# Skill-expert feed-forward, then layer norm and routed ternary expert feed-forward

A Trainium2 kernel in raw Bass, and a series of changes to it. Each change is traced through the code, then its result is given.

The kernel runs a gated feed-forward with a shared and per-batch chosen skill experts, normalises the result, then applies a ternary feed-forward with one shared and eight routed experts. The second stage is a list `UNITS` of sixteen entries: four shared, four dense (experts in pairs on the last batch) and eight tile units of tokens sorted by expert through DRAM. For each unit the tensor engine runs `first_layer` and `second_layer`, the scalar engine `silu`, and the vector engine takes the product out of `ps_y`, into `x_tok` for shared and dense units and into `y_sb` for tiles. Tile results go back to DRAM, are gathered by the GpSimd queue and are added to `x_tok` by `finish`, after which the sync engine stores `x_tok` by batches. The semaphores `z_done`, `silu_done`, `y_done` and `y_taken` order the units, and `out_ready` and `out_stored` order the stores.

## The inputs

The reference program's inputs, by name, type and shape:

~~~text
x: float32 [8, 256, 128]
cond_8: float32 [8, 8]
L0_cond_skill_gate: float32 [8, 128, 512]
L0_cond_skill_up: float32 [8, 128, 512]
L0_cond_skill_down: float32 [8, 512, 128]
L0_cond_shared_gate: float32 [128, 512]
L0_cond_shared_up: float32 [128, 512]
L0_cond_shared_down: float32 [512, 128]
L0_ffn_shared_w1: float32 [256, 128]
L0_ffn_shared_w2: float32 [128, 256]
L0_ffn_expert_w1: float32 [8, 256, 128]
L0_ffn_expert_w2: float32 [8, 128, 256]
L0_ffn_router_w: float32 [8, 128]
L0_ffn_ln_gamma: float32 [128]
L0_ffn_ln_beta: float32 [128]
~~~

## The kernel

This version passes the check below. Parts that the changes do not touch are left out, as marked.

~~~python
from contextlib import ExitStack
import concourse.bass as bass
from concourse import mybir
P = 128
ALU = mybir.AluOpType
ACT = mybir.ActivationFunctionType
F32 = mybir.dt.float32
F16 = mybir.dt.float16
U32 = mybir.dt.uint32
AX = mybir.AxisListType.X
WS = 256.0
LN_EPS = 1e-5
MIN_SCALE = 1e-5
def span(start, size):
    return slice(start, start + size) if isinstance(start, int) else bass.ds(start, size)
def moe_adaln_ffn(nc, x, cond, g_w, u_w, d_w, sg_w, su_w, sd_w, fs1, fs2, fe1, fe2, router, gamma, beta, out):
    B, S, D = x.shape
    E, _, I = g_w.shape
    NE, F, _ = fe1.shape
    assert (B, S, D, E, I, NE, F) == (8, 256, P, 8, 512, 8, 256)
    T = B * S
    BT = 2 * S
    NB = T // BT
    NT = BT // P
    NJ = S // P
    W = 3 * I
    SH = E
    NF = NE + 1
    FC = F // P
    K2 = 2
    F2_DVE = 6
    DOWN_LAG = 3
    SHQ = 2 * B
    NQ = SHQ + 4 * B
    PARTS = [(0, NT), (NT, NT), (2 * NT, NT), (3 * NT, NJ), (3 * NT + NJ, NJ)]
    TT = NB * NT
    NG = 2
    G0 = [0, 2 * NT]
    GN = [2 * NT, NT + NJ]
    GP = [2, 4]
    GT = [n + NE - 1 for n in GN]
    DN = TT - NJ
    TILE_UNITS = [(0, 0, 4), (0, 4, 4), (0, 8, 4), (0, 12, 3), (1, 0, 4), (1, 4, 3), (1, 7, 3), (1, 10, 3)]
    assert all(sum(n for g, _, n in TILE_UNITS if g == h) == GT[h] for h in range(NG))
    ND0 = 1
    UNITS = ([("shared", n) for n in range(NB)] + [("dense", d) for d in range(ND0)]
             + [("tiles", j) for j in range(len(TILE_UNITS))] + [("dense", d) for d in range(ND0, NE // 2)])
    T0 = UNITS.index(("tiles", 0))
    T1 = T0 + len(TILE_UNITS)
    LAST_SHARED = UNITS.index(("shared", NB - 1))
    SPLITS = [u for u, (kind, _) in enumerate(UNITS) if kind != "dense"]
    RING = [u for u in SPLITS if u != LAST_SHARED]
    sorted_dram = [nc.dram_tensor(f"sorted_scratch{g}", (GT[g] * P, D), F32, kind="Internal").ap() for g in range(NG)]
    routed_dram = [nc.dram_tensor(f"routed_scratch{g}", (GT[g] * P, D), F32, kind="Internal").ap() for g in range(NG)]
    with ExitStack() as ctx:
        def sb(name, shape, dt=F32):
            return ctx.enter_context(nc.sbuf_tensor(name, shape, dt))
        def sem(name):
            return ctx.enter_context(nc.semaphore(name))
        ident = sb("ident", [P, P])
        zeros = sb("zeros", [P, P])
        earlier = sb("earlier", [P, P], F16)
        ones = sb("ones", [P, P], F16)
        below_e = sb("below_e", [P, NE, NE])
        tile_start = sb("tile_start", [P, NE, GN[0]])
        tile_no = sb("tile_no", [P, GT[0], NE])
        rank_desc = sb("rank_desc", [P, NT, NE])
        neg_half = sb("neg_half", [P, NT])
        cond_sb = sb("cond_sb", [P, B, E])
# ... lines 70 to 80 left out
        SH_SLOT = 4
        SLOTS = [3] + [e // 2 + 1 if e % 2 else e // 2 - 1 for e in range(1, E)]
# ... lines 83 to 150 left out
        def bank(name):
            return ctx.enter_context(nc.psum_tensor(name, [P, 512], F32))
# ... lines 153 to 232 left out
        y_done = sem("y_done")
        y_taken = sem("y_taken")
        dense_step = sem("dense_step")
        gates_done = sem("gates_done")
# ... lines 237 to 239 left out
        prob_done = sem("prob_done")
        out_ready = sem("out_ready")
        out_stored = sem("out_stored")
        block = ctx.enter_context(nc.Block())
        def w_cols(e, part, col):
            return span(e * (2 * W) + (part * W + col), P)
        def raw_cols(slot, part):
            return region[:, span(slot * W + part * I, I)]
        def raw_down(slot):
            return raw_cols(slot, 2).rearrange("p (c d) -> p c d", d=D)
        def w_hi(e, col, size):
            return span(e * (2 * W) + col, size)
        def w_lo(e, col, size):
            return span(e * (2 * W) + (W + col), size)
        def spread(ap, n):
            return ap.unsqueeze(2).broadcast_to([P, ap.shape[1], n])
        def over_rows(ap, n):
            return ap.unsqueeze(1).broadcast_to([P, n, ap.shape[1]])
        def alo_of(Q):
            return (alo_pool, Q + 1) if Q < SHQ else (alo_dve, Q - SHQ + 1)
        def part_cols(part):
            first, tiles = PARTS[part]
            return [(first + t, slice((first + t) % NT * P, ((first + t) % NT + 1) * P)) for t in range(tiles)]
        def unit_rows(j):
            _, first, tiles = TILE_UNITS[j]
            return slice(first * P, (first + tiles) * P)
        def group_units(g):
            return [j for j, (h, _, _) in enumerate(TILE_UNITS) if h == g]
        def hx_of(u):
            return hx_last if u == LAST_SHARED or UNITS[u][0] == "dense" else hx16[RING.index(u) % 2]
        def split_no(u):
            return SPLITS.index(u if UNITS[u][0] != "dense" else LAST_SHARED)
        @block.sync
        def _(sp):
            def load_x(n):
                sp.dma_start(x_tok[:, n * BT:(n + 1) * BT].rearrange("p (b r) -> p b r", b=2),
                             x[2 * n:2 * n + 2].rearrange("b (p j) d -> p b (j d)", j=NJ)).then_inc(x_in[n], 16)
            def load_expert(e):
                slot, done = SLOTS[e], expert_in[e % 2]
                if e >= 2:
                    sp.wait_ge(done, 48 * (e // 2))
                users = [at for at in range(e) if SLOTS[at] == slot]
                if slot == SH_SLOT or users:
                    sp.wait_ge(wlo_done, max(users[-1] + 2, 3) if users else 1)
                sp.dma_start(raw_cols(slot, 0), g_w[e]).then_inc(done, 16)
                sp.dma_start(raw_cols(slot, 1), u_w[e]).then_inc(done, 16)
                sp.dma_start(raw_down(slot), d_w[e].rearrange("(c p) d -> p c d", p=P)).then_inc(done, 16)
            load_x(0)
            sp.dma_start(raw_cols(SH_SLOT, 1), su_w).then_inc(shared_in[1], 16)
            load_expert(0)
            load_x(1)
            sp.dma_start(raw_down(SH_SLOT), sd_w.rearrange("(c p) d -> p c d", p=P)).then_inc(shared_in[2], 16)
            load_x(2)
            load_x(3)
            load_expert(1)
            sp.dma_start(router_sb[:, :], router).then_inc(small_in, 16)
            sp.dma_start(gamma_sb[:, :], gamma.rearrange("(p a) -> p a", a=1)).then_inc(small_in, 16)
            sp.dma_start(beta_sb[:, :], beta.rearrange("(p a) -> p a", a=1)).then_inc(small_in, 16)
            for e in range(2, E):
                load_expert(e)
                if e == 3:
                    sp.dma_start(f1_raw[:, 0:F].rearrange("p (c d) -> p c d", d=D),
                                 fs1.rearrange("(c p) d -> p c d", p=P)).then_inc(ffn_in, 16)
                    sp.dma_start(f2_raw[:, 0:F], fs2).then_inc(ffn_in, 16)
                if e == 4:
                    sp.dma_start(f1_raw[:, F:].rearrange("p (c d) -> p c d", d=D),
                                 fe1.rearrange("e (c p) d -> p (e c) d", p=P)).then_inc(ffn_in, 16)
                if e == 6:
                    sp.dma_start(f2_raw[:, F:].rearrange("p (e f) -> p e f", f=F),
                                 fe2.rearrange("e d f -> d e f")).then_inc(ffn_in, 16)
            sp.wait_ge(const_done, 1)
            for g in range(NG):
                sp.dma_start(sorted_dram[g].rearrange("(i p) d -> p i d", p=P),
                             over_rows(zeros[:, :], GT[g])).then_inc(cleared, 16)
            sp.wait_ge(wlo_done, E + 1)
            for f in range(NF):
                sp.wait_ge(tern_done, f + 1)
                for c in range(FC):
                    cols = slice(f * F + c * P, f * F + (c + 1) * P)
                    sp.dma_start(tern1T[:, cols], tern1[:, cols], transpose=True).then_inc(tern_in[f > 0], 16)
            for j, (g, _, n) in enumerate(TILE_UNITS):
                sp.wait_ge(scattered[g], 16 * GN[g])
                if j >= 4:
                    sp.wait_ge(ht_done, j - 3)
                sp.dma_start(hs_sb[j % 4][:, 0:n, :],
                             sorted_dram[g][unit_rows(j)].rearrange("(i p) d -> p i d", p=P)).then_inc(hs_in[j % 4], 16)
            def store(first, n, count):
                sp.wait_ge(out_ready, count)
                sp.dma_start(out[first:first + n].rearrange("b (p j) d -> p b (j d)", j=NJ),
                             x_tok[:, first * S:(first + n) * S].rearrange("p (b r) -> p b r", b=n)
                             ).then_inc(out_stored, 16)
            store(0, 2, 1)
            store(2, 2, 2)
            store(B - 1, 1, 3)
            store(4, 2, 4)
            store(B - 2, 1, 5)
            sp.wait_ge(out_stored, 16 * 5)
        @block.tensor
        def _(pe):
            def gate_up(Q, e):
                half, batch = Q % 2, Q // 2 if Q < SHQ else (Q - SHQ) // 4
                xs = slice(batch * S, (batch + 1) * S)
                for bank_, base, used, done in ((ps_gate[half], 0, gelu_done, gate_done),
                                                (ps_up[half], I, prod_done, gu_done)):
                    if Q >= 2:
                        pe.wait_ge(used, Q - 1)
                    if Q == 0:
                        pe.wait_ge(shared_split, 1 + base // I)
                    for m in range(2):
                        col = base + (2 * half + m) * P
                        dst = bank_[:, m * S:(m + 1) * S]
                        pe.matmul(dst, w16[:, w_cols(e, 0, col)], x16[:, 0, xs], start=True, stop=False)
                        pe.matmul(dst, w16[:, w_cols(e, 0, col)], x16[:, 1, xs], start=False, stop=False)
                        last = pe.matmul(dst, w16[:, w_cols(e, 1, col)], x16[:, 0, xs], start=False, stop=True)
                    last.then_inc(done, 1)
            def down(Q, e):
                if Q < SHQ:
                    batch, first, final = Q // 2, Q % 2 == 0, Q % 2 == 1
                    if first and batch >= 2:
                        pe.wait_ge(out_taken, batch - 1)
                    if Q == 0:
                        pe.wait_ge(wlo_done, 1)
                else:
                    batch, first, final = (Q - SHQ) // 4, Q % 4 == 0, Q % 4 == 3
                    if first:
                        pe.wait_ge(out_taken, B + batch - 1)
                alo, count = alo_of(Q)
                pe.wait_ge(alo, count)
                dst = ps_out[batch % 2][:, 0:S]
                for m in range(2):
# ... lines 370 to 375 left out
            def x_transpose(n):
                pe.wait_ge(x_in[n], 16)
                if n >= 2:
                    pe.wait_ge(xlo_done, n - 1)
                for t in range(NT):
                    last = pe.transpose(x_bank[n][:, t * P:(t + 1) * P],
                                        x_tok[:, (n * NT + t) * P:(n * NT + t + 1) * P], ident[:, :])
                last.then_inc(xt_done, 1)
            def to_tokens(part):
                first, tiles = PARTS[part]
                pe.wait_ge(out_taken, B + (first + tiles) // NJ)
                if part >= 1:
                    pe.wait_ge(norm_done, min(part, 3))
                for _, cols in part_cols(part):
                    last = pe.transpose(t1_bank[part][:, cols], c_sb[:, cols], ident[:, :])
                last.then_inc(t1_done, 1)
            def to_features(part, bank_free, count):
                pe.wait_ge(norm_done, part + 1)
                pe.wait_ge(bank_free, count)
                for t, cols in part_cols(part):
                    last = pe.transpose(t2_bank[part][:, cols], norm[:, t, :], ident[:, :])
                last.then_inc(t2_done, 1)
            def logits(part):
                at = PARTS[part][0] % NT * P
                pe.wait_ge(h_done, part + 1)
                for i, (t, _) in enumerate(part_cols(part)):
                    last = pe.matmul(t2_bank[part][:, at + i * NE:at + (i + 1) * NE], h_all[:, t * P:(t + 1) * P],
                                     routerT[:, :], start=True, stop=True)
                last.then_inc(logits_done, 1)
            def second_weights(k, bank_, bank_free, count):
                pe.wait_ge(bank_free, count)
                for f in range(2 * k, min(2 * k + 2, NF)):
                    if f < F2_DVE:
                        pe.wait_ge(wq_dve, f + 1)
                    else:
                        pe.wait_ge(wq_pool, f - F2_DVE + 1)
                    for c in range(FC):
# ... lines 413 to 415 left out
            def ranks(g):
                pe.wait_ge(chosen_done, GP[g])
                wide = (GN[g] + 1) * NE
                picks = chosen_e[g][:, :, :].rearrange("p t e -> p (t e)")
                pe.matmul(ps_b[:, 0:wide], earlier[:, :], picks, start=True, stop=False)
                for s in range(1, GN[g] + 1):
                    last = pe.matmul(ps_b[:, s * NE:wide], ones[:, :], picks[:, 0:wide - s * NE], start=False,
                                     stop=s == GN[g])
                last.then_inc(rank_done, 1)
            def chosen(m):
                at = (m // 2) * 8 + m % 2
                return pe.value_load(top_i[0:1, at:at + 1], min_val=0, max_val=E - 1)
# ... lines 428 to 465 left out
            def sorted_T(j):
                n = TILE_UNITS[j][2]
                pe.wait_ge(hs_in[j % 4], 16 * (j // 4 + 1))
                if j >= 2:
                    pe.wait_ge(ht_taken, j - 1)
                elif j == 1:
                    pe.wait_ge(w2_done, 5)
                else:
                    pe.wait_ge(norm_done, len(PARTS))
                for t in range(n):
                    last = pe.transpose(ps_hT[j % 2][:, t * P:(t + 1) * P], hs_sb[j % 4][:, t, :], ident[:, :])
                last.then_inc(ht_done, 1)
            tile_experts = {}
            def experts_of(j):
                g, first, n = TILE_UNITS[j]
                pe.wait_ge(tiles_ready, g + 1)
                _, tile_experts[j] = nc.values_load_multi_w_load_instructions(
                    tile_e[g][0:1, first:first + n], engines=[mybir.EngineType.PE], min_val=1, max_val=NE,
                    bass_reorder=False)
            def first_layer(u):
                kind, at = UNITS[u]
                hx = hx_of(u)
                pe.wait_ge(hx_done, split_no(u) + 1)
                if kind == "shared":
                    pe.wait_ge(tern_in[0], 16 * FC)
                else:
                    pe.wait_ge(tern_in[1], 16 * FC * NE)
                for k in range(2):
                    if u == 0:
                        pe.wait_ge((gelu_done, prod_done)[k], NQ - 1)
                    else:
                        pe.wait_ge(silu_done, 2 * u + k - 1)
                    if kind == "shared":
                        for part in range(2):
                            last = pe.matmul(ps_z[k][:, :], tern1T[:, k * P:(k + 1) * P], hx[:, part, :],
                                             start=part == 0, stop=part == 1)
                    elif kind == "dense":
                        f = 2 * at + k + 1
                        for c in range(FC):
                            for part in range(2):
                                last = pe.matmul(ps_z[k][:, c * S:(c + 1) * S],
                                                 tern1T[:, f * F + c * P:f * F + (c + 1) * P], hx[:, part, S:2 * S],
                                                 start=part == 0, stop=part == 1)
                    else:
                        for t in range(2 * k, min(2 * k + 2, TILE_UNITS[at][2])):
                            for c in range(FC):
                                w = tern1T[:, bass.ds(tile_experts[at][t] * F + c * P, P)]
                                col = (t % 2) * F + c * P
                                for part in range(2):
                                    last = pe.matmul(ps_z[k][:, col:col + P], w, hx[:, part, t * P:(t + 1) * P],
                                                     start=part == 0, stop=part == 1)
                    last.then_inc(z_done, 1)
            def second_layer(u):
                kind, at = UNITS[u]
                pe.wait_ge(w2_done, 1 if kind == "shared" else 5)
                if u < 2:
                    pe.wait_ge((gelu_done, prod_done)[u], NQ)
                else:
                    pe.wait_ge(y_taken, u - 1)
                pe.wait_ge(silu_done, 2 * u + 2)
                for t in range(TILE_UNITS[at][2] if kind == "tiles" else NT):
                    for c in range(FC):
                        if kind == "shared":
                            s = s_sb[(2 * u + c) % 4][:, t * P:(t + 1) * P]
                            w = w2q[:, c * P:(c + 1) * P]
                        elif kind == "dense":
                            s = s_sb[(2 * u + t // NJ) % 4][:, c * S + t % NJ * P:c * S + (t % NJ + 1) * P]
                            f = 2 * at + t // NJ + 1
                            w = w2q[:, f * F + c * P:f * F + (c + 1) * P]
                        else:
                            col = (t % 2) * F + c * P
                            s = s_sb[(2 * u + t // 2) % 4][:, col:col + P]
                            w = w2q[:, bass.ds(tile_experts[at][t] * F + c * P, P)]
                        last = pe.matmul(ps_y[u % 2][:, t * P:(t + 1) * P], s, w, start=c == 0, stop=c == FC - 1)
                last.then_inc(y_done, 1)
            first_layer(0)
            down(NQ - 3, experts[NQ - 3])
            to_features(2, w2_done, 4)
            to_tokens(3)
            down(NQ - 2, experts[NQ - 2])
            first_layer(1)
            logits(2)
            down(NQ - 1, experts[NQ - 1])
            second_layer(0)
            to_features(3, ldif_done, 3)
            to_tokens(4)
            second_weights(4, ps_hT[1], out_taken, 2 * B)
            first_layer(2)
            logits(3)
            second_layer(1)
            to_features(4, norm_done, 4)
            ranks(1)
            second_layer(2)
            logits(4)
            experts_of(0)
            first_layer(3)
            first_layer(4)
            second_layer(3)
            for u in range(4, T0 - 1):
                first_layer(u + 1)
                second_layer(u)
            sorted_T(0)
            second_layer(T0 - 1)
            sorted_T(1)
            for j in range(len(TILE_UNITS)):
                first_layer(T0 + j)
                if j + 1 < len(TILE_UNITS):
                    experts_of(j + 1)
                if j + 2 < len(TILE_UNITS):
                    sorted_T(j + 2)
                if j >= 1:
                    second_layer(T0 + j - 1)
            for u in range(T1, len(UNITS)):
                first_layer(u)
                second_layer(u - 1)
            second_layer(len(UNITS) - 1)
        @block.scalar
        def _(act):
            act.dma_start(raw_cols(SH_SLOT, 0), sg_w).then_inc(shared_in[0], 16)
            act.dma_start(cond_sb[:, :, :].rearrange("p b e -> p (b e)"),
                          cond.rearrange("b e -> (b e)").partition_broadcast(P)).then_inc(cond_in, 16)
            act.wait_ge(const_step, 3)
            act.activation(shift[:, :], neg_half[:, :], ACT.Gelu_apprx_tanh)
            def shared_hi(part):
                act.wait_ge(shared_in[part], 16)
                act.activation(w16[:, w_hi(SH, part * I, I)], raw_cols(SH_SLOT, part), ACT.Copy,
                               scale=WS).then_inc(whi_done, 1)
            def x_hi(n):
                act.wait_ge(xt_done, n + 1)
                act.activation(x16[:, 0, n * BT:(n + 1) * BT], x_bank[n][:, :], ACT.Copy).then_inc(xhi_done, 1)
            def expert_hi(e, slot, part, done, loads):
                act.wait_ge(expert_in[done], loads)
                act.activation(w16[:, w_hi(e, part * I, I)], raw_cols(slot, part), ACT.Copy,
                               scale=WS).then_inc(whi_done, 1)
            def gelu(Q):
                act.wait_ge(gate_done, Q + 1)
                if Q >= 2:
                    act.wait_ge(prod_done, Q - 1)
                act.activation(g_sb[:, Q % 2, :], ps_gate[Q % 2][:, :], ACT.Gelu_apprx_tanh,
                               scale=1.0 / WS).then_inc(gelu_done, 1)
            def act_part_hi(Q):
                act.wait_ge(prod_done, Q + 1)
                if Q >= 4:
                    act.wait_ge(down_done, Q - 3)
                act.activation(a16[:, Q % 4, 0, :], a_sb[:, Q % 2, :], ACT.Copy).then_inc(ahi_done, 1)
# ... lines 611 to 634 left out
            def abs_sums(f):
                if f >= 1:
                    act.wait_ge(abs_done, f)
                for c in range(FC):
                    act.activation(abs_junk[:, c * P:(c + 1) * P], f1_raw[:, (f * FC + c) * P:(f * FC + c + 1) * P],
                                   ACT.Abs, scale=1.0 / D, accum_out=sums[:, 3 * f + c:3 * f + c + 1])
                act.activation(abs_junk[:, F:2 * F], f2_raw[:, f * F:(f + 1) * F], ACT.Abs, scale=1.0 / F,
                               accum_out=sums[:, 3 * f + FC:3 * f + FC + 1]).then_inc(abs_done, 1)
            def second_weights(k, bank_):
                cols = slice(2 * k * F, min(2 * k + 2, NF) * F)
                act.wait_ge(w2t_done, k + 1)
                act.activation(w2q[:, cols], bank_[:, 0:cols.stop - cols.start], ACT.Copy).then_inc(w2_done, 1)
            def normalise(part):
                act.wait_ge(rstd_done, part + 1)
                for t, cols in part_cols(part):
                    last = act.activation(norm[:, t, :], t1_bank[part][:, cols], ACT.Identity,
                                          bias=shift[:, t % NT:t % NT + 1], scale=rstd[:, t % NT:t % NT + 1])
                last.then_inc(norm_done, 1)
            def features(part):
                first, tiles = PARTS[part]
                act.wait_ge(t2_done, part + 1)
                act.activation(h_all[:, first * P:(first + tiles) * P],
                               t2_bank[part][:, first % NT * P:(first % NT + tiles) * P], ACT.Identity, bias=beta_sb[:, :],
                               scale=gamma_sb[:, :]).then_inc(h_done, 1)
            act.wait_ge(small_in, 48)
# ... lines 660 to 685 left out
            def sorted_features(j):
                n = TILE_UNITS[j][2] * P
                act.wait_ge(ht_done, j + 1)
                if j >= 2:
                    act.wait_ge(hx_done, split_no(UNITS.index(("tiles", j - 2))) + 1)
                act.activation(hsT[j % 2][:, 0:n], ps_hT[j % 2][:, 0:n], ACT.Identity, bias=beta_sb[:, :],
                               scale=gamma_sb[:, :]).then_inc(ht_taken, 1)
            def silu(u):
                kind, at = UNITS[u]
                if u >= 2:
                    act.wait_ge(y_done, u - 1)
                if kind == "tiles":
                    g, first, n = TILE_UNITS[at]
                    act.wait_ge(tile_scales, g + 1)
                for k in range(2):
                    dst = s_sb[(2 * u + k) % 4]
                    act.wait_ge(z_done, 2 * u + k + 1)
                    if kind == "shared":
                        last = act.activation(dst[:, :], ps_z[k][:, :], ACT.Silu, scale=scales[:, k:k + 1])
                    elif kind == "dense":
                        for c in range(FC):
                            f = 2 * at + k + 1
                            last = act.activation(dst[:, c * S:(c + 1) * S], ps_z[k][:, c * S:(c + 1) * S], ACT.Silu,
                                                  scale=scales[:, 3 * f + c:3 * f + c + 1])
                    else:
                        for t in range(2 * k, min(2 * k + 2, n)):
                            for c in range(FC):
                                col = (t % 2) * F + c * P
                                last = act.activation(dst[:, col:col + P], ps_z[k][:, col:col + P], ACT.Silu,
                                                      scale=tile_scale[g][:, c, first + t:first + t + 1])
                    last.then_inc(silu_done, 1)
            def store_routed(j):
                g, _, n = TILE_UNITS[j]
                act.wait_ge(y_taken, UNITS.index(("tiles", j)) + 1)
                act.dma_start(routed_dram[g][unit_rows(j)].rearrange("(i p) d -> p i d", p=P),
                              y_sb[j % 2][:, 0:n, :]).then_inc(y_stored[j % 2], 16)
            act_part_hi(NQ - 1)
            act.wait_ge(thr_done, NF)
            silu(0)
            features(2)
            normalise(3)
            silu(1)
            features(3)
            second_weights(4, ps_hT[1])
            normalise(4)
            silu(2)
            features(4)
            silu(3)
            silu(4)
            act.wait_ge(ldif_done, len(PARTS))
            act.activation(lth[:, :, :], ldif[:, :, :], ACT.Tanh, scale=0.5).then_inc(gate_tanh, 1)
            for u in range(5, T0):
                silu(u)
            sorted_features(0)
            sorted_features(1)
            for j in range(len(TILE_UNITS)):
                silu(T0 + j)
                if j + 2 < len(TILE_UNITS):
                    sorted_features(j + 2)
                if j >= 1:
                    store_routed(j - 1)
            for u in range(T1, len(UNITS)):
                silu(u)
                if u == T1:
                    store_routed(len(TILE_UNITS) - 1)
            if T1 == len(UNITS):
                store_routed(len(TILE_UNITS) - 1)
        @block.vector
        def _(dve):
            def weight_lo(e, slot, part):
                return dve.scalar_tensor_tensor(out=w16[:, w_lo(e, part * I, I)], in0=raw_cols(slot, part),
                                                scalar=WS, in1=w16[:, w_hi(e, part * I, I)],
                                                op0=ALU.mult, op1=ALU.subtract)
            def x_lo(n):
                dve.wait_ge(xhi_done, n + 1)
                dve.tensor_tensor(x16[:, 1, n * BT:(n + 1) * BT], x_bank[n][:, :], x16[:, 0, n * BT:(n + 1) * BT],
                                  ALU.subtract).then_inc(xlo_done, 1)
            for part in range(2):
                dve.wait_ge(whi_done, part + 1)
                weight_lo(SH, SH_SLOT, part).then_inc(shared_split, 1)
# ... lines 766 to 774 left out
            def product(Q, weight):
                dve.wait_ge(gelu_done, Q + 1)
                dve.wait_ge(gu_done, Q + 1)
                if Q >= 2:
                    alo, count = alo_of(Q - 2)
                    dve.wait_ge(alo, count)
                dve.scalar_tensor_tensor(out=a_sb[:, Q % 2, :], in0=g_sb[:, Q % 2, :], scalar=weight,
                                         in1=ps_up[Q % 2][:, :], op0=ALU.mult, op1=ALU.mult).then_inc(prod_done, 1)
            def act_part_lo(Q):
                dve.wait_ge(ahi_done, Q + 1)
                dve.wait_ge(down_done, Q - 3)
                dve.tensor_tensor(a16[:, Q % 4, 1, :], a_sb[:, Q % 2, :], a16[:, Q % 4, 0, :],
                                  ALU.subtract).then_inc(alo_dve, 1)
            def take_shared(b):
                dve.wait_ge(down_done, 2 * b + 2)
                dve.tensor_scalar(shared[:, b * S:(b + 1) * S], ps_out[b % 2][:, 0:S], 1.0 / (WS * WS), None,
                                  ALU.mult).then_inc(out_taken, 1)
# ... lines 792 to 823 left out
            def take_batch(b):
                n = b // 2
                dve.wait_ge(down_done, SHQ + 4 * b + 4)
                if b % 2 == 0 and n >= 1:
                    dve.wait_ge(t1_done, n)
                dve.scalar_tensor_tensor(out=c_sb[:, (b % 2) * S:(b % 2 + 1) * S], in0=ps_out[b % 2][:, 0:S],
                                         scalar=1.0 / (WS * WS), in1=shared[:, b * S:(b + 1) * S],
                                         op0=ALU.mult, op1=ALU.add).then_inc(out_taken, 1)
            def statistics(part):
                first, tiles = PARTS[part]
                cols = slice(first % NT, first % NT + tiles)
                dve.wait_ge(t1_done, part + 1)
                for t, at in part_cols(part):
# ... lines 837 to 847 left out
            def choose(part):
# ... lines 849 to 852 left out
                if first >= DN:
                    picks = dense_e[:, :, :]
                else:
                    g = int(first >= G0[1])
                    picks = chosen_e[g][:, first - G0[g]:first - G0[g] + n, :]
# ... lines 858 to 869 left out
            SS = 10
# ... lines 871 to 896 left out
            def tile_tables(g):
# ... lines 898 to 914 left out
                for c in range(FC):
                    last = dve.tensor_reduce(tile_scale[g][:, c, :], tile_sc[:, c, 0:tiles, :], AX, ALU.add)
                last.then_inc(tile_scales, 1)
            def split(u):
                kind, at = UNITS[u]
                dst, no = hx_of(u), split_no(u)
                if kind == "shared":
                    n, src = BT, h_all[:, at * BT:(at + 1) * BT]
                    dve.wait_ge(h_done, len(PARTS) if u == LAST_SHARED else at + 1)
                else:
                    n = TILE_UNITS[at][2] * P
                    src = hsT[at % 2][:, 0:n]
                    dve.wait_ge(ht_taken, at + 1)
                if u in RING and RING.index(u) >= 2:
                    dve.wait_ge(z_done, 2 * RING[RING.index(u) - 2] + 2)
                dve.tensor_copy(dst[:, 0, 0:n], src).then_inc(hx_hi, 1)
                dve.wait_ge(hx_hi, no + 1)
                dve.tensor_tensor(dst[:, 1, 0:n], src, dst[:, 0, 0:n], ALU.subtract).then_inc(hx_done, 1)
            def add_shared(u):
                n = UNITS[u][1]
                mine = x_tok[:, n * BT:(n + 1) * BT]
                dve.wait_ge(y_done, u + 1)
                dve.tensor_tensor(mine, ps_y[u % 2][:, :], mine, ALU.add).then_inc(y_taken, 1)
            def take_routed(u):
                j = UNITS[u][1]
                n = TILE_UNITS[j][2]
                dve.wait_ge(y_done, u + 1)
                if j >= 2:
                    dve.wait_ge(y_stored[j % 2], 16 * (j // 2))
                dve.tensor_copy(y_sb[j % 2][:, 0:n, :].rearrange("p i d -> p (i d)"),
                                ps_y[u % 2][:, 0:n * P]).then_inc(y_taken, 1)
            def add_dense(u):
                d = UNITS[u][1]
                dve.wait_ge(gates_done, 1)
                dve.wait_ge(y_done, u + 1)
                dve.wait_ge(y_taken, u)
                for k in range(2):
                    for t in range(NJ):
                        mine = x_tok[:, (DN + t) * P:(DN + t + 1) * P]
                        y = ps_y[u % 2][:, (k * NJ + t) * P:(k * NJ + t + 1) * P]
                        last = dve.scalar_tensor_tensor(out=mine, in0=y, scalar=gate[:, t, 2 * d + k:2 * d + k + 1],
                                                        in1=mine, op0=ALU.mult, op1=ALU.add)
                    if k == 0:
                        last.then_inc(dense_step, 1)
                        dve.wait_ge(dense_step, d + 1)
                last.then_inc(y_taken, 1)
            def round_second(f):
                two = slice(3 * f + FC, 3 * f + 3)
# ... lines 963 to 972 left out
            for Q in range(SHQ, NQ):
# ... lines 974 to 996 left out
                if (i, q) in seconds:
                    round_second(seconds.index((i, q)))
            act_part_lo(NQ - 1)
            statistics(3)
# ... lines 1001 to 1011 left out
            choose(4)
            add_shared(3)
            dve.wait_ge(gate_tanh, 1)
            dve.tensor_scalar(lden[:, :, :], lth[:, :, :], -1.0, 1.0, ALU.mult, ALU.add).then_inc(gstep, 1)
            dve.wait_ge(gstep, 1)
            dve.reciprocal(lden[:, :, :], lden[:, :, :]).then_inc(gstep, 1)
            dve.wait_ge(gstep, 2)
            dve.scalar_tensor_tensor(out=lex[:, :, :], in0=lth[:, :, :], scalar=1.0, in1=lden[:, :, :],
                                     op0=ALU.add, op1=ALU.mult).then_inc(gstep, 1)
            dve.wait_ge(gstep, 3)
            dve.tensor_reduce(lsum[:, :], lex[:, :, :], AX, ALU.add).then_inc(gstep, 1)
            dve.wait_ge(gstep, 4)
            dve.reciprocal(prob[:, :], lsum[:, :]).then_inc(prob_done, 1)
            dve.wait_ge(prob_done, 1)
            dve.wait_ge(chosen_done, len(PARTS))
            dve.tensor_tensor(gate[:, :, :], dense_e[:, :, :], spread(prob[:, DN:TT], NE),
                              ALU.mult).then_inc(gates_done, 1)
            def finish(g, first, last_tile):
                dve.wait_ge(gathered[g], 16 * GN[g])
                for t in range(first, last_tile):
                    mine = x_tok[:, t * P:(t + 1) * P]
                    last = dve.scalar_tensor_tensor(out=mine, in0=routed[:, t, :], scalar=prob[:, t:t + 1], in1=mine,
                                                    op0=ALU.mult, op1=ALU.add)
                last.then_inc(out_ready, 1)
            for u in range(4, T0 - 1):
                add_dense(u)
            split(T0)
            add_dense(T0 - 1)
            split(T0 + 1)
            for j in range(len(TILE_UNITS)):
                if j + 2 < len(TILE_UNITS):
                    split(T0 + j + 2)
                take_routed(T0 + j)
            if T1 < len(UNITS):
                add_dense(T1)
            finish(0, 0, NT)
            finish(0, NT, 2 * NT)
            for u in range(T1 + 1, len(UNITS)):
                add_dense(u)
            dve.wait_ge(y_taken, len(UNITS))
            dve.sem_inc(out_ready, 1)
            finish(1, 2 * NT, 3 * NT)
            finish(1, 3 * NT, DN)
        @block.gpsimd
        def _(pool):
            pool.memset(ident[:, :], 0.0).then_inc(const_step, 1)
            pool.wait_ge(const_step, 1)
            pool.affine_select(out=ident[:, :], in_=ident[:, :], compare_op=ALU.not_equal, fill=1.0, base=0,
                               pattern=[[-1, P]], channel_multiplier=1).then_inc(const_step, 1)
            pool.wait_ge(const_step, 2)
            for e in range(NE):
                pool.memset(rank_desc[:, :, e], float(NE - e))
            pool.memset(neg_half[:, :], -0.5).then_inc(const_step, 1)
            pool.memset(zeros[:, :], 0.0).then_inc(const_done, 1)
            pool.memset(ones[:, :], 1.0).then_inc(const_step, 1)
            pool.memset(below_e[:, :, :], 1.0).then_inc(const_step, 1)
            for g in range(NG):
                pool.memset(chosen_e[g][:, :, :], 0.0)
            pool.memset(past[:, :, :], 1.0)
            pool.iota(tile_start[:, :, :], pattern=[[0, NE], [P, GN[0]]], base=0, channel_multiplier=0,
                      allow_small_or_imprecise_dtypes=True)
            pool.iota(tile_no[:, :, :], pattern=[[1, GT[0]], [0, NE]], base=0, channel_multiplier=0,
                      allow_small_or_imprecise_dtypes=True)
            pool.wait_ge(const_step, 5)
            pool.affine_select(out=earlier[:, :], in_=ones[:, :], compare_op=ALU.is_gt, fill=0.0, base=0,
# ... lines 1077 to 1107 left out
            def round_second(f):
                two = slice(3 * f + FC, 3 * f + 3)
                f2 = f2_raw[:, f * F:(f + 1) * F]
                for sign, (dst, op) in enumerate(((above2p, ALU.is_gt), (below2p, ALU.is_lt))):
                    last = pool.tensor_scalar(dst[:, :], f2, halves[:, sign, two], scales[:, two], op, ALU.mult)
                last.then_inc(second_pool, 1)
                pool.wait_ge(second_pool, f - F2_DVE + 1)
                pool.tensor_tensor(f2, above2p[:, :], below2p[:, :], ALU.subtract).then_inc(wq_pool, 1)
                pool.wait_ge(wq_pool, f - F2_DVE + 1)
            def deviation(part):
                first, tiles = PARTS[part]
                cols = slice(first % NT, first % NT + tiles)
                pool.wait_ge(var_done, part + 1)
                if part >= 1:
# ... lines 1122 to 1125 left out
            def scatter(g, t):
                pool.indirect_dma_start(out=sorted_dram[g],
                                        out_offset=bass.IndirectOffsetOnAxis(ap=slot_u[g][:, t:t + 1], axis=0),
                                        in_=norm[:, G0[g] + t, :], in_offset=None).then_inc(scattered[g], 16)
            def gather(g):
                for r in range(2):
                    pool.wait_ge(y_stored[r], 16 * ((group_units(g)[-1] + 1) // 2))
                for t in range(GN[g]):
                    pool.indirect_dma_start(out=routed[:, G0[g] + t, :], out_offset=None, in_=routed_dram[g],
                                            in_offset=bass.IndirectOffsetOnAxis(ap=slot_u[g][:, t:t + 1], axis=0)
                                            ).then_inc(gathered[g], 16)
# ... lines 1137 to 1159 left out
_INS = ["x", "cond_8", "L0_cond_skill_gate", "L0_cond_skill_up", "L0_cond_skill_down", "L0_cond_shared_gate",
        "L0_cond_shared_up", "L0_cond_shared_down", "L0_ffn_shared_w1", "L0_ffn_shared_w2", "L0_ffn_expert_w1",
        "L0_ffn_expert_w2", "L0_ffn_router_w", "L0_ffn_ln_gamma", "L0_ffn_ln_beta"]
def kernel(**inputs):
# ... lines 1164 to 1168 left out
    for name in _INS:
        a = np.ascontiguousarray(inputs[name])
        arrays[f"in_{name}"] = a
        args.append(nc.dram_tensor(f"in_{name}", a.shape, mybir.dt.from_np(a.dtype), kind="ExternalInput").ap())
    out = nc.dram_tensor("out", arrays["in_x"].shape, F32, kind="ExternalOutput").ap()
# ... lines 1174 to 1177 left out
~~~

## The check

Each version is built for the chip and then run in the instruction-level simulator with its race detector on. The run must end, and the outputs must be finite and agree with the reference within bounds. A version can fail by a data race (a PSUM bank conflict among them), a semaphore race, a deadlock, NaN or inf, wrong values, a read of memory that it has not written, or a refusal by the build. The simulator fills memory that was never written with NaN and refuses most reads of bytes that still belong to an earlier tile.

## Change 1, to the kernel above

~~~diff
--- before.py
+++ after.py
@@ -323,16 +323,16 @@
                     sp.wait_ge(ht_done, j - 3)
                 sp.dma_start(hs_sb[j % 4][:, 0:n, :],
                              sorted_dram[g][unit_rows(j)].rearrange("(i p) d -> p i d", p=P)).then_inc(hs_in[j % 4], 16)
-            def store(first, n, count):
-                sp.wait_ge(out_ready, count)
+            def store(first, n, ready, count):
+                sp.wait_ge(ready, count)
                 sp.dma_start(out[first:first + n].rearrange("b (p j) d -> p b (j d)", j=NJ),
                              x_tok[:, first * S:(first + n) * S].rearrange("p (b r) -> p b r", b=n)
                              ).then_inc(out_stored, 16)
-            store(0, 2, 1)
-            store(2, 2, 2)
-            store(B - 1, 1, 3)
-            store(4, 2, 4)
-            store(B - 2, 1, 5)
+            store(0, 2, out_ready, 1)
+            store(2, 2, out_ready, 2)
+            store(B - 1, 1, y_taken, len(UNITS) if T1 < len(UNITS) else T0)
+            store(4, 2, out_ready, 3)
+            store(B - 2, 1, out_ready, 4)
             sp.wait_ge(out_stored, 16 * 5)
         @block.tensor
         def _(pe):
@@ -1033,8 +1033,7 @@
                     last = dve.scalar_tensor_tensor(out=mine, in0=routed[:, t, :], scalar=prob[:, t:t + 1], in1=mine,
                                                     op0=ALU.mult, op1=ALU.add)
                 last.then_inc(out_ready, 1)
-            for u in range(4, T0 - 1):
-                add_dense(u)
+            T0 = UNITS.index(("tiles", 0))
             split(T0)
             add_dense(T0 - 1)
             split(T0 + 1)
@@ -1048,8 +1047,6 @@
             finish(0, NT, 2 * NT)
             for u in range(T1 + 1, len(UNITS)):
                 add_dense(u)
-            dve.wait_ge(y_taken, len(UNITS))
-            dve.sem_inc(out_ready, 1)
             finish(1, 2 * NT, 3 * NT)
             finish(1, 3 * NT, DN)
         @block.gpsimd
~~~

The batch B - 1 store now waits on y_taken instead of out_ready, the explicit out_ready increment goes and later counts drop by one, and the vector function assigns T0 itself in place of an add_dense loop. Two things are to be checked: whether T0 is bound before every read in the vector function, and whether each store's count follows the last write to its rows of x_tok.

An assignment to `T0` anywhere in the vector function makes the name local throughout it. The printed reads there are `split(T0)`, `add_dense(T0 - 1)`, `split(T0 + 1)`, `split(T0 + j + 2)` and `take_routed(T0 + j)`, all below the assignment, and no printed inner function reads it. Its value is 5, and the removed loop was `range(4, 4)`, without a trip. The name is bound at each read and no call is lost.

`T1` is 13 and `len(UNITS)` is 16, so `store(B - 1, ...)` waits for `y_taken` 16. Each unit adds one, and `add_dense(15)` waits for 15 before its last instruction adds the sixteenth. The store's columns 1792 to 2047 are written by `add_shared(3)` and four `add_dense` calls; `finish(1, 3 * NT, DN)` ends with tile 13. VectorE's queue is strict FIFO (the Trainium skill, "PSUM — Partial Sum Buffer"), so 16 follows those writes. The four `finish` calls raise `out_ready` to 1, 2, 3 and 4 for tiles 0-3, 4-7, 8-11 and 12-13, which are the counts and rows of the other four stores.

Verdict: it passes the check.

Result: the version passed the check.

## Change 2, on top of change 1

This one passes the check and is taken as given; a later change starts from it.

~~~diff
--- before.py
+++ after.py
@@ -1033,7 +1033,8 @@
                     last = dve.scalar_tensor_tensor(out=mine, in0=routed[:, t, :], scalar=prob[:, t:t + 1], in1=mine,
                                                     op0=ALU.mult, op1=ALU.add)
                 last.then_inc(out_ready, 1)
-            T0 = UNITS.index(("tiles", 0))
+            for u in range(4, T0 - 1):
+                add_dense(u)
             split(T0)
             add_dense(T0 - 1)
             split(T0 + 1)
~~~

## Change 3, to the kernel above

~~~diff
--- before.py
+++ after.py
@@ -42,7 +42,7 @@
     DN = TT - NJ
     TILE_UNITS = [(0, 0, 4), (0, 4, 4), (0, 8, 4), (0, 12, 3), (1, 0, 4), (1, 4, 3), (1, 7, 3), (1, 10, 3)]
     assert all(sum(n for g, _, n in TILE_UNITS if g == h) == GT[h] for h in range(NG))
-    ND0 = 1
+    ND0 = 4
     UNITS = ([("shared", n) for n in range(NB)] + [("dense", d) for d in range(ND0)]
              + [("tiles", j) for j in range(len(TILE_UNITS))] + [("dense", d) for d in range(ND0, NE // 2)])
     T0 = UNITS.index(("tiles", 0))
~~~

ND0 goes from 1 to 4, so all dense units run before the tile units and T1 equals len(UNITS). Two things are to be checked: whether the waits among first_layer, silu, second_layer, add_dense and split(T0) can all be met in the new order, and whether the last tile unit still gets its store_routed and out_ready its increments when nothing follows the tiles.

Units 4 to 7 are now dense, `T0` is 8 and `T1` is 16. `second_layer(7)` needs `y_taken` 6, which `add_dense(5)` gives before `split(8)`. That split needs `sorted_T(0)`, issued before `second_layer(7)`. These waits can be met, and `if T1 == len(UNITS)` stores the last tile unit.

`if T1 < len(UNITS)` and `range(T1 + 1, len(UNITS))` run nothing on the vector engine. All 4 + 4 + 8 increments of `y_taken` come from calls in front of `finish(0, 0, NT)`, so `dve.wait_ge(y_taken, len(UNITS))` waits for none of the eight `finish` instructions before it. A semaphore op runs on the sequencer, which waits only for earlier engine instructions to be dispatched, not to complete (the Trainium skill, "PSUM — Partial Sum Buffer").

`dve.sem_inc(out_ready, 1)` is thus unordered with the increment that ends `finish(0, 0, NT)`. `store(0, 2, 1)` waits for `out_ready` 1, and either can supply it. If `sem_inc` does, the store reads tiles 0 to 3 of `x_tok` before the routed term is added.

Verdict: it fails with a semaphore race.

Result: the version failed with a semaphore race.

~~~text
SemaphoreRace: SP (I-151) waits for semaphore $190 out_ready >= 1, which can be met by DVE (I-6518) (incremented it to 1) and also by DVE (I-6525) (incremented it to 3): on hardware the wait may pass after either.
~~~

## Change 4, on top of change 2

~~~diff
--- before.py
+++ after.py
@@ -1042,12 +1042,14 @@
                 if j + 2 < len(TILE_UNITS):
                     split(T0 + j + 2)
                 take_routed(T0 + j)
-            if T1 < len(UNITS):
-                add_dense(T1)
+            u = T0 + len(TILE_UNITS)
+            add_dense(u)
             finish(0, 0, NT)
             finish(0, NT, 2 * NT)
-            for u in range(T1 + 1, len(UNITS)):
-                add_dense(u)
+            add_dense(u + 1)
+            add_dense(u + 2)
+            dve.wait_ge(y_taken, len(UNITS))
+            dve.sem_inc(out_ready, 1)
             finish(1, 2 * NT, 3 * NT)
             finish(1, 3 * NT, DN)
         @block.gpsimd
~~~

The vector function calls add_dense for three written-out units after the tiles instead of by T1, and again waits on y_taken and increments out_ready before the last two finish calls. Two things are to be checked: whether add_dense covers every unit after the tiles exactly once, and whether each out_ready count a store waits for is reached only after its x_tok rows are finished.

`T0` is 5 and `TILE_UNITS` has eight entries, so `u` is 13. `UNITS[13]` to `UNITS[15]` are dense units 1 to 3, and the calls are `add_dense(13)`, `add_dense(14)` and `add_dense(15)`. Each waits for `y_taken` at its own number and adds one, ending at 16. Every unit after the tiles is added exactly once.

`out_ready` now rises to 1 and 2 by the first two `finish` calls, to 3 by `dve.sem_inc(out_ready, 1)`, then to 4 and 5 by the last two. The sync engine still has `store(4, 2, out_ready, 3)`, so the `sem_inc` alone releases it. That store reads tiles 8 to 11 of `x_tok`. `finish(1, 2 * NT, 3 * NT)`, issued after the `sem_inc`, rewrites these tiles and waits only for `gathered[1]` 96, never for `out_stored`. The DMA read and the vector write are unordered, and the output can lack the routed term.

`store(B - 2, 1, out_ready, 4)` is likewise early for tiles 12 and 13. It is issued after the other store, and tile 8 is written first, so the fault shows there first.

Verdict: it fails with a data race.

Result: the version failed with a data race.

~~~text
RaceCondition: Single-core race (core 0)
WRITE(x_tok) without proper synchronization with prior op READ(x_tok) that updates out_stored to 64, but this WRITE only waited on out_stored >= 0. The prior op is SDMA packets on HWDGE queue of SP (qSPDynamicHW) engines 0,1,2,3,4,5,6,7,8,9,10,11,12,13,14,15 (#67 on engine 0).
Prior Instruction I-157 :  SP DMACopy wait:S[out_ready]>=3 out=[dt.float32@out_set+131072:[[256, 128], [32768, 2], [1, 256]]] in=[dt.float32@x_tok_set+1024:[[2048, 128], [256, 2], [1, 256]]] queue=qSPDynamicHW mode=Copy oob_is_err=True cce_op=AluOpType.bypass single_packet=False ant_dge_precooked=True  update:S[out_stored]+=16
[cut]
~~~
